# A change to a kernel

A Trainium2 kernel in raw Bass. Each change is traced through the code before it is run; then its result is given, and at the end why.

## The inputs

The reference program's inputs, by name, type and shape:

~~~text
x: float32 [16, 512, 128]
adj: float32 [16, 512, 512]
L0_gnn_eps: float32 [1]
L0_gnn_W1: float32 [128, 256]
L0_gnn_b1: float32 [256]
L0_gnn_W2: float32 [256, 128]
L0_gnn_b2: float32 [128]
L1_gnn_w_se: float32 [3, 128]
L1_gnn_b_se: float32 [3]
L1_gnn_conv1_w: float32 [128, 128, 1]
L1_gnn_bn1_g: float32 [128]
L1_gnn_bn1_b: float32 [128]
L1_gnn_bn1_m: float32 [128]
L1_gnn_bn1_v: float32 [128]
L1_gnn_conv2_w: float32 [128, 128, 17]
L1_gnn_bn2_g: float32 [128]
L1_gnn_bn2_b: float32 [128]
L1_gnn_bn2_m: float32 [128]
L1_gnn_bn2_v: float32 [128]
L1_gnn_w_msg: float32 [128, 128]
L1_gnn_b_msg: float32 [128]
L1_gnn_w_ih: float32 [384, 256]
L1_gnn_b_ih: float32 [384]
L1_gnn_w_hh: float32 [384, 128]
L1_gnn_b_hh: float32 [384]
L2_gnn_W: float32 [128, 128]
L2_gnn_a1: float32 [128]
L2_gnn_a2: float32 [128]
L2_gnn_g1: float32 [512]
L2_gnn_b1: float32 [512]
L2_gnn_g2: float32 [512]
L2_gnn_b2: float32 [512]
L2_gnn_g3: float32 [128]
L2_gnn_b3: float32 [128]
L3_gnn_W_w: float32 [128, 128]
L3_gnn_W_b: float32 [128]
L3_gnn_a_w: float32 [256]
L3_gnn_a_b: float32 [1]
~~~

## The kernel

This version passes the check below. Parts that the changes do not touch are left out, as marked.

~~~python
from contextlib import ExitStack
import numpy as np
import concourse.bass as bass
from concourse import mybir
P = 128
ALU = mybir.AluOpType
# ... lines 7 to 12 stand in the diff
RSQRT_MAGIC = float(0x5F3759DF)
RSQRT_STEPS = 11
# ... lines 15 to 20 left out
CI = {n: i for i, n in enumerate(COLS)}
ROWS = ["b2", "b_msg", "W_b"]
RI = {n: i for i, n in enumerate(ROWS)}
class Steps:
    def __init__(self, eng, sem, b, per_batch):
        self.eng, self.sem, self.base, self.per, self.k = eng, sem, b * per_batch, per_batch, 0
    def did(self, ins):
        ins.then_inc(self.sem, 1)
        self.k += 1
    def wait(self):
        self.eng.wait_ge(self.sem, self.base + self.k)
    def end(self):
        assert self.k == self.per, (self.k, self.per)
# ... lines 34 to 42 left out
        st.did(eng.scalar_tensor_tensor(out=tmp, in0=y, scalar=-0.5, in1=y, op0=ALU.mult, op1=ALU.mult))
# ... lines 44 to 46 left out
        st.did(eng.scalar_tensor_tensor(out=y, in0=tmp, scalar=1.5, in1=y, op0=ALU.add, op1=ALU.mult))
# ... lines 48 to 61 left out
def norm_root(pool, st, t, c15):
    for i in range(3):
# ... lines 64 to 69 left out
        st.did(pool.tensor_tensor(t.a[:, :], t.a[:, :], c15[:, :], ALU.add))
        st.wait()
        st.did(pool.tensor_tensor(t.y[:, :], t.y[:, :], t.a[:, :], ALU.mult))
    st.end()
def norm_apply(eng, sem, dst, src, t):
# ... lines 75 to 81 stand in the diff
    TAPS = conv2.shape[1]
    PAD = TAPS // 2
    BN = B * N
    with ExitStack() as ctx:
        def sb(name, shape, dt=F32):
            return ctx.enter_context(nc.sbuf_tensor(name, shape, dt))
        def sem(name):
            return ctx.enter_context(nc.semaphore(name))
        x2_dram = nc.dram_tensor("x2_dram", (B, P, C * D), F32).ap()
        wh_dram = nc.dram_tensor("wh_dram", (B, P, C * D), F32).ap()
        hp_dram = nc.dram_tensor("hp_dram", (B, P, N), F32).ap()
        ei_dram = nc.dram_tensor("ei_dram", (B, 1, N), F32).ap()
# ... lines 94 to 114 stand in the diff
        l3wt = sb("l3wt", [P, D])
        ident = sb("ident", [P, P])
# ... lines 117 to 121 left out
        bnsc = sb("bnsc", [P, 2])
        bnbi = sb("bnbi", [P, 2])
        half_b = sb("half_b", [P, 2])
# ... lines 125 to 150 stand in the diff
        E12 = sb("E12", [P, B, C, 2])
        c15 = sb("c15", [P, C])
# ... lines 153 to 156 left out
        na = norm_tiles("na")
        nb = norm_tiles("nb")
        lv = sb("lv", [P, C])
        lr = sb("lr", [P, C])
        lt = sb("lt", [P, C])
        ET = sb("ET", [B * C, P])
        e1 = sb("e1", [P, B * C])
        ejT = sb("ejT", [P, C, B])
        mb = sb("mb", [P, B])
        mtot = sb("mtot", [P, 1])
        e1c = sb("e1c", [P, B * C])
        vare = sb("vare", [P, 1])
        mbc = sb("mbc", [P, B])
        mj = sb("mj", [P, C])
        dj = sb("dj", [P, C, B])
        djq = sb("djq", [P, C, B])
        vj = sb("vj", [P, C])
# ... lines 174 to 180 stand in the diff
        st3 = sb("st3", [P, B, 6])
        mv3 = sb("mv3", [P, 2])
        a3 = sb("a3", [P, 4])
# ... lines 184 to 196 stand in the diff
        s_half = sem("s_half")
        s_agg = sem("s_agg")
        s_h0 = sem("s_h0")
        s_hid = sem("s_hid")
# ... lines 201 to 208 left out
        s_x1T = sem("s_x1T")
        s_s = sem("s_s")
        s_srow = sem("s_srow")
        s_slr = sem("s_slr")
        s_nsq = sem("s_nsq")
# ... lines 214 to 219 stand in the diff
        s_dist = sem("s_dist")
        s_exp = sem("s_exp")
        s_A = sem("s_A")
        s_cv = sem("s_cv")
        s_cvx = sem("s_cvx")
        s_xc = sem("s_xc")
        s_nmp = sem("s_nmp")
        s_xn = sem("s_xn")
        s_gate = sem("s_gate")
# ... lines 229 to 231 left out
        s_gru = sem("s_gru")
        s_n = sem("s_n")
        s_tv = sem("s_tv")
# ... lines 235 to 239 left out
        s_e = sem("s_e")
# ... lines 241 to 243 left out
        DIST = [6, 7, 1, 2]
        STAT3 = 1 + RSQRT_STEPS + 4
        STAT1 = 22 + RSQRT_STEPS
        PB = [4, 5, 6, 4]
# ... lines 248 to 255 stand in the diff
                iteration(i * 2 + 1, 1, False, False)
                iteration(i * 2 + 2, 0, False, False)
# ... lines 258 to 311 left out
        hT, x2l, elT, pT4, eT4, y3 = xT, xk, hidT[:, 0, :], hidT[:, 1, :], zT[:, 0, :], yk
        x3T = x1T[:, 0, :]
        hB = msg
        gB = whk
# ... lines 316 to 337 stand in the diff
            load_adj(0)
# ... lines 339 to 344 stand in the diff
            def store_wh(b):
                sp.wait_ge(s_whk, b + 1)
                sp.dma_start(wh_dram[b], whk[:].rearrange("p c d -> p (c d)")).then_inc(s_whst, 16)
            def sp_iteration(t, p, first, last):
# ... lines 349 to 351 left out
                if not first:
                    if not last:
                        sp.wait_ge(s_adj, 16 * (t + 1))
                        load_adj(t + 1)
                    store_x2(t - 1)
                    store_wh(t - 1)
# ... lines 358 to 363 stand in the diff
            sp.wait_ge(s_whst, 16 * B)
            sp.wait_ge(s_x2st, 16 * B)
            def load_ebc(b, p, s):
                sp.dma_start(ebc[p][:], ei_dram[b].broadcast_to((P, N))).then_inc(s, 16)
# ... lines 368 to 406 left out
            def fourth(t, ahead):
# ... lines 408 to 412 left out
                sp.dma_start(out[t].rearrange("(c p) d -> p c d", p=P), outk).then_inc(s_out, 16)
# ... lines 414 to 423 left out
        def _(pool):
            pool.wait_ge(s_w, 16 * N_WLOAD)
            pool.wait_ge(s_pre, PRE_STEPS)
            def make_xb(b):
                pool.wait_ge(s_x, 32 * (b + 1))
# ... lines 429 to 434 stand in the diff
                pool.tensor_scalar(msg[:], msg[:], 0.0, None, ALU.max).then_inc(s_msgr, 1)
            def root(n, b, tiles):
# ... lines 437 to 442 stand in the diff
                if not first:
# ... lines 444 to 451 stand in the diff
            def scores(t):
                for c in range(C):
                    pool.wait_ge(s_mC, C * t + c + 1)
                    if not isinstance(t, int):
# ... lines 456 to 459 left out
                    pool.tensor_scalar(zT[:, c, :], LT[:, c, :], c2[:, c:c + 1], d2[:, c:c + 1],
                                       ALU.mult, ALU.add).then_inc(s_z, 1)
# ... lines 462 to 471 left out
            def elu_sum(b):
# ... lines 473 to 475 left out
                pool.tensor_tensor(elT, eT4, pT4, ALU.add).then_inc(s_el, 1)
# ... lines 477 to 491 left out
        def _(act):
            act.wait_ge(s_w, 16 * N_WLOAD)
            act.wait_ge(s_pre, PRE_STEPS)
            def hidden(b):
                for h in range(2):
                    act.wait_ge(s_hid, 2 * b + h + 1)
                    if not (isinstance(b, int) and b == 0):
                        act.wait_ge(s_y, b)
                    act.activation(hidT[:, h, :], bank[3 + h][:], ACT.Relu,
                                   bias=col[:, CI["b1_0"] + h:CI["b1_0"] + h + 1]).then_inc(s_hidr, 1)
            def x1_t(b, p, old):
# ... lines 503 to 508 stand in the diff
                if not (isinstance(b, int) and b == 0):
                    act.wait_ge(s_e, b)
                act.copy(x2T[:], bank[5][:]).then_inc(s_x2T, 1)
# ... lines 512 to 530 stand in the diff
                    x2_t(t - 1)
# ... lines 532 to 546 stand in the diff
                act.wait_ge(s_gru, 6 * t + 2)
                act.activation(nT[:], nT[:], ACT.Tanh,
                               bias=col[:, CI["b_ih_n"]:CI["b_ih_n"] + 1]).then_inc(s_n, 1)
# ... lines 550 to 554 left out
            act.copy(ET[:], bank[0][0:B * C, 0:P]).then_inc(s_ETc, 1)
            def normed(b, p, c, s):
                act.activation(LT[:, c, :], ebc[p][:], ACT.Identity, bias=tt1[:, b, c:c + 1],
                               scale=s1[:, c:c + 1]).then_inc(s, 1)
# ... lines 559 to 576 left out
            def product_out(t):
# ... lines 578 to 581 left out
                act.copy(hpT[:], bank[7][:]).then_inc(s_hpe, 1)
# ... lines 583 to 612 left out
            def head(b, first):
# ... lines 614 to 616 left out
                act.copy(x3T, bank[1][:]).then_inc(s_x3T, 1)
            def head_e(b, p, old):
# ... lines 619 to 622 left out
                for k in range(2):
                    act.activation(fx[:, p, k, :], ef[:, :, k], ACT.Exp, bias=ec[:, k:k + 1]).then_inc(s_efx, 1)
            def fourth(t, p, first, last):
# ... lines 626 to 630 left out
                act.copy(numT, bank[3][:]).then_inc(s_numc, 1)
# ... lines 632 to 634 left out
                act.copy(denr[0:1, :], bank[4][0:1, :]).then_inc(s_denc, 1)
# ... lines 636 to 650 left out
        @block.vector
        def _(dve):
            pre = Steps(dve, s_pre, 0, PRE_STEPS)
# ... lines 654 to 667 stand in the diff
                                      col[:, CI["b_hh_r"]:CI["b_hh_r"] + 2], ALU.add))
            rsqrt(dve, pre, bnv[:], bnr[:], bnt[:], col[:, CI["bn1_v"]:CI["bn1_v"] + 2], LN_EPS)
            pre.did(dve.tensor_tensor(bnsc[:], bnr[:], col[:, CI["bn1_g"]:CI["bn1_g"] + 2], ALU.mult))
            pre.wait()
            pre.did(dve.tensor_tensor(bnt[:], bnsc[:], col[:, CI["bn1_m"]:CI["bn1_m"] + 2], ALU.mult))
            pre.wait()
# ... lines 674 to 676 left out
            dve.tensor_scalar(ec[:, 0:1], bank[7][:, 4:5], sc[:, 1:2], None, ALU.add).then_inc(s_half, 1)
            dve.tensor_copy(ec[:, 1:2], bank[7][:, 5:6]).then_inc(s_half, 1)
# ... lines 679 to 691 stand in the diff
                if not (isinstance(b, int) and b == 0):
                    dve.wait_ge(s_x1t, b)
                dve.tensor_tensor(yk[:], tok(bank[6]), xk[:], ALU.add).then_inc(s_ysb, 1)
                dve.wait_ge(s_ysb, b + 1)
                norm_stats(dve, Steps(dve, s_st[1], b, STAT_STEPS), yk, na)
# ... lines 697 to 699 left out
            def make_x2(b):
                dve.wait_ge(s_tv, b + 1)
# ... lines 702 to 708 left out
            def keep_wh(b):
                dve.wait_ge(s_wh, b + 1)
                if not (isinstance(b, int) and b == 0):
                    dve.wait_ge(s_whst, 16 * b)
                dve.tensor_copy(whk[:], tok(bank[7])).then_inc(s_whk, 1)
                dve.wait_ge(s_e, b + 1)
# ... lines 715 to 722 stand in the diff
                dve.tensor_tensor(msg[:], tok(bank[3]), row[:, RI["b_msg"]:RI["b_msg"] + 1, :].broadcast_to((P, C, D)),
# ... lines 724 to 733 stand in the diff
                    if c == 3 and not first:
# ... lines 735 to 751 stand in the diff
                st.did(dve.scalar_tensor_tensor(out=nT[:], in0=trT[:], scalar=1.0, in1=ghT[:],
                                                op0=ALU.add, op1=ALU.mult))
                st.wait()
                dve.wait_ge(s_gate, GATES * (t + 1))
                st.did(dve.scalar_tensor_tensor(out=nT[:], in0=nT[:], scalar=0.5, in1=bank[6][:],
# ... lines 757 to 765 left out
                if not first:
                    dve.wait_ge(s_tv, t)
# ... lines 768 to 829 left out
            with dve.Fori(0, B) as b:
                for c in range(C + 1):
                    if c < C:
                        leaky(b, c, s_lB, s_mB)
                    if c:
                        dve.wait_ge(s_mB, C * b + c)
                        dve.bn_stats(st2[:, c - 1, b, :], LT[:, c - 1, :]).then_inc(s_bB, 1)
# ... lines 837 to 846 left out
            dve.tensor_tensor(d2[:], col[:, CI["be2_0"]:CI["be2_0"] + C], d2[:], ALU.subtract).then_inc(s_st2, 1)
# ... lines 848 to 854 left out
            def third_rest(t):
                for c in range(C):
                    dve.wait_ge(s_pt, C * t + c + 1)
                    dve.tensor_tensor(PA[c], bank[PB[c]][:], adj[:, t, c, :], ALU.mult).then_inc(s_pa, 1)
# ... lines 859 to 866 left out
            def recip(t, c):
                dve.wait_ge(s_ex, C * t + c + 1)
                if not (isinstance(t, int) and t == 0):
                    dve.wait_ge(s_pn, C * t)
                dve.reciprocal(rrec[:, c:c + 1], rsum[:, c:c + 1]).then_inc(s_rr, 1)
# ... lines 872 to 877 stand in the diff
            third_rest(0)
# ... lines 879 to 902 left out
            def head(b):
                dve.wait_ge(s_et, b + 1)
                dve.wait_ge(s_x2l, 16 * (b + 1))
                dve.scalar_tensor_tensor(out=y3[:], in0=tok(bank[0]), scalar=-1.0, in1=x2l[:], op0=ALU.add,
                                         op1=ALU.add).then_inc(s_y3, 1)
# ... lines 908 to 912 left out
            def head_g(b, p, first):
                dve.wait_ge(s_h3, b + 1)
                dve.tensor_tensor(hB[:], tok(bank[2]), row[:, RI["W_b"]:RI["W_b"] + 1, :].broadcast_to((P, C, D)),
                                  ALU.add).then_inc(s_hb, 1)
# ... lines 917 to 922 left out
            def tail(t, p):
# ... lines 924 to 931 left out
                for c in range(C):
                    dve.scalar_tensor_tensor(out=y4[:, c, :], in0=tok(bank[5])[:, c, :], scalar=fw[:, 2, c:c + 1],
                                             in1=x3k[p][:, c, :], op0=ALU.mult, op1=ALU.add).then_inc(s_y4, 1)
# ... lines 935 to 962 left out
        @block.tensor
# ... lines 964 to 969 stand in the diff
                return ins
# ... lines 971 to 977 stand in the diff
            mm(bank[7][:, 4:6], AT[:, 0, 0:P], a34, True, True).then_inc(s_prep, 1)
            pe.wait_ge(s_pre, PRE_STEPS)
            pe.wait_ge(s_half, 4)
            def aggregate(b):
# ... lines 982 to 995 stand in the diff
                    pe.wait_ge(s_exp, C * (b - 1) + 1)
                for c in range(C):
                    for h in range(2):
                        ins = mm(bank[6][:, c * D:(c + 1) * D], hidT[:, h, c * P:(c + 1) * P], w2s[:, h, :],
                                 h == 0, h == 1)
                ins.then_inc(s_y, 1)
# ... lines 1002 to 1004 left out
            def turn_v(b):
                pe.wait_ge(s_gru, 6 * (b + 1))
                turn4(bank[5], vT).then_inc(s_tv, 1)
# ... lines 1008 to 1010 left out
            def third_in(b):
# ... lines 1012 to 1014 left out
                else:
                    pe.wait_ge(s_exp, C * (b + 1) + 3)
                for c in range(C):
                    ins = mm(bank[7][:, c * D:(c + 1) * D], x2T[:, c * P:(c + 1) * P], l2wt[:], True, True)
                ins.then_inc(s_wh, 1)
                for c in range(C):
                    ins = mm(bank[1][:, 2 * c:2 * c + 2], x2T[:, c * P:(c + 1) * P], v12[:], True, True)
# ... lines 1022 to 1045 stand in the diff
                    pe.wait_ge(s_gh, t)
                for c in range(C):
# ... lines 1048 to 1062 stand in the diff
                    turn_x2(t - 1)
                if not last:
                    y_rows(t + 1)
                conv(9, TAPS).then_inc(s_cv, 1)
                if not first:
                    third_in(t - 1)
                pe.wait_ge(s_A, C * (t + 1))
                pe.wait_ge(s_msgr, t + 1)
                for c in range(C):
                    ins = mm(bank[2][:], msg[:, c, :], AT[:, c, :], c == 0, c == C - 1)
                ins.then_inc(s_nmp, 1)
                if not last:
                    turn_x1(t + 1)
                if not first:
                    pe.wait_ge(s_whk, t)
# ... lines 1078 to 1097 stand in the diff
            iterations(pe, iteration)
            turn_v(B - 1)
# ... lines 1100 to 1102 left out
            mm(bank[1][:, 0:B * C], ones[:], e1[:], True, True).then_inc(s_mbp, 1)
            pe.transpose(bank[0][0:B * C, 0:P], e1[:], ident[:]).then_inc(s_ET, 1)
            pe.wait_ge(s_ps, 9)
            mm(bank[2][:, 0:B * C], ones[:], e1c[:], True, True).then_inc(s_vp, 1)
            def third_turn(t, first):
                for c in range(C):
# ... lines 1109 to 1111 left out
                    for k in range(C):
                        ins = pe.transpose(bank[c][:, k * P:(k + 1) * P], zT[:, k, c * P:(c + 1) * P], ident[:])
                    ins.then_inc(s_zt, 1)
            def third_turn_back(t, first):
                pe.wait_ge(s_pn, C * (t + 1))
                for c in range(C):
# ... lines 1118 to 1121 left out
                    for k in range(C):
                        ins = pe.transpose(bank[PB[c]][:, k * P:(k + 1) * P], PTs[k][:, c * P:(c + 1) * P], ident[:])
                    ins.then_inc(s_pt, 1)
            def third_product(t, first):
# ... lines 1126 to 1128 left out
                for c in range(C):
                    pe.wait_ge(s_pa, C * t + c + 1)
                    ins = mm(bank[7][:], whk[:, c, :], PA[c], c == 0, c == C - 1)
                ins.then_inc(s_hp, 1)
# ... lines 1133 to 1150 left out
            def head_h(b, first):
# ... lines 1152 to 1155 left out
                for c in range(C):
                    pe.matmul(bank[7][:, 2 * c:2 * c + 2], x3T[:, c * P:(c + 1) * P], v34[:], start=True, stop=True)
                    ins = mm(bank[2][:, c * D:(c + 1) * D], x3T[:, c * P:(c + 1) * P], l3wt[:], True, True)
                ins.then_inc(s_h3, 1)
            def tail_num(t, first):
# ... lines 1161 to 1164 left out
                for c in range(C):
                    ins = mm(bank[3][:], gB[:, c, :], adj[:, t, c, :], c == 0, c == C - 1)
                ins.then_inc(s_num, 1)
            def tail_den(t, p):
                for c in range(C):
                    ins = mm(bank[4][0:1, :], fx[:, p, 1, c:c + 1], adj[:, t, c, :], c == 0, c == C - 1)
                ins.then_inc(s_den, 1)
            def tail_turn(t, first):
# ... lines 1173 to 1177 left out
                for c in range(C):
                    ins = mm(bank[6][:, c:c + 1], denr[0:1, c * P:(c + 1) * P], ones[0:1, 0:1], True, True)
                ins.then_inc(s_dt, 1)
# ... lines 1181 to 1189 left out
                    head_h(t + 1, False)
            head_turn(0, True)
# ... lines 1192 to 1201 stand in the diff
    cols = {"g3": a["L2_gnn_g3"], "b3": a["L2_gnn_b3"], "a1": a["L2_gnn_a1"], "a2": a["L2_gnn_a2"],
            "l3_a1": a["L3_gnn_a_w"][:D], "l3_a2": a["L3_gnn_a_w"][D:], "W_b": a["L3_gnn_W_b"]}
    for i, v in enumerate(parts(a["L0_gnn_b1"], 2)):
        cols[f"b1_{i}"] = v
# ... lines 1206 to 1211 left out
    for new, old in (("g1", "g1"), ("be1", "b1"), ("g2", "g2"), ("be2", "b2")):
        for i, v in enumerate(parts(a[f"L2_gnn_{old}"], N // P)):
            cols[f"{new}_{i}"] = v
    arrays = {
        "x_tok": a["x"], "x_fm": a["x"].transpose(0, 2, 1), "adj_t": a["adj"].transpose(0, 2, 1),
        "w1": a["L0_gnn_W1"], "w2": a["L0_gnn_W2"],
# ... lines 1218 to 1224 stand in the diff
        "ident_in": np.eye(P, dtype=np.float32),
    }
    arrays = {k: np.ascontiguousarray(v) for k, v in arrays.items()}
# ... lines 1228 to 1234 left out
~~~

## The check

Each version is built for the chip and then run in the instruction-level simulator with its race detector on. The run must end, and the outputs must be finite and agree with the reference within bounds. A version can fail by a data race, a semaphore race, a deadlock, NaN or inf, wrong values, a read of memory that it has not written, or a refusal by the build. The simulator fills memory that was never written with NaN and refuses most reads of bytes that still belong to an earlier tile.

## Change 1, to the kernel above

~~~diff
--- before.py
+++ after.py
@@ -7,6 +7,7 @@
 ACT = mybir.ActivationFunctionType
 AX = mybir.AxisListType
 F32 = mybir.dt.float32
+F32R = mybir.dt.float32r
 I32 = mybir.dt.int32
 LN_EPS = 1e-5
 SLOPE = 0.2
@@ -75,7 +76,7 @@
     for c in range(4):
         eng.tensor_scalar(dst[:, c, :], src[:, c, :], t.mv[:, c, 0:1], t.y[:, c:c + 1],
                           ALU.subtract, ALU.mult).then_inc(sem, 1)
-def build(nc, x_tok, x_fm, adj_t, w1, w2, cols, rows, scal, b_se, w_se, conv1, conv2, w_msg, w_ih, w_hh,
+def build(nc, x_tok, x_fm, adj_t, w1, w2, cols, rows, scal, masks, w_se, conv1, conv2, w_msg, w_ih, w_hh,
           l2_w, l2_wt, l3_w, l3_wt, ident_in, out):
     B, N, D = x_tok.shape
     C = N // P
@@ -94,21 +95,40 @@
         bank = [ctx.enter_context(nc.psum_tensor(f"bank{i}", [P, 512], F32)) for i in range(8)]
         def tok(t):
             return t[:, :].rearrange("p (c d) -> p c d", c=C)
+        def pair(name, shape):
+            return tmp.enter_context(nc.sbuf_tensor(name + "_hi", shape, F32R)), \
+                tmp.enter_context(nc.sbuf_tensor(name + "_lo", shape, F32R))
+        with ExitStack() as tmp:
+            w1p = pair("w1", [P, 2 * D])
+            conv1p = pair("conv1", [P, D])
+            conv2p = pair("conv2", [P, TAPS, D])
+            wihp = pair("wih", [P, 2, 3 * D])
+            whhp = pair("whh", [P, 3 * D])
+            w2s = tmp.enter_context(nc.sbuf_tensor("w2s", [P, 2, D], F32))
+            wmsg = tmp.enter_context(nc.sbuf_tensor("wmsg", [P, D], F32))
+        WSLOTS = 4
+        RING = B - WSLOTS
+        def adj_slot(b):
+            return (b + RING - WSLOTS) % RING + WSLOTS
         adj = sb("adj", [P, B, C, N])
+        with ExitStack() as tmp:
+            h0p = pair("h0", [P, N])
+            x1p = [pair(f"x1_{i}", [P, N]) for i in range(2)]
+            c1p = pair("c1", [P, N + 2 * PAD])
+            xcp = pair("xc", [P, N])
+            xnp_ = pair("xn", [P, N])
+            Rt = tmp.enter_context(nc.sbuf_tensor("Rt", [P, N], F32R))
+            Lt = tmp.enter_context(nc.sbuf_tensor("Lt", [P, N], F32R))
+        zT = sb("zT", [P, C, N])
+        PTs = [sb(f"PT{i}", [P, N]) for i in range(C)]
+        ebc = [sb(f"ebc{i}", [P, N]) for i in range(2)]
+        outk_ = sb("outk", [P, C, D])
+        st2_ = sb("st2", [P, C, B, 6])
         xk = sb("xk", [P, C, D])
         xT = sb("xT", [P, N])
-        w1s = sb("w1s", [P, 2 * D])
-        w2s = sb("w2s", [P, 2, D])
         col = sb("col", [P, len(COLS)])
         row = sb("row", [P, len(ROWS), D])
         sc = sb("sc", [P, 2])
-        bse = sb("bse", [3, 1])
-        wse = sb("wse", [P, 3])
-        conv1s = sb("conv1s", [P, D])
-        conv2s = sb("conv2s", [P, TAPS, D])
-        wmsg = sb("wmsg", [P, D])
-        wih = sb("wih", [P, 2, 3 * D])
-        whh = sb("whh", [P, 3 * D])
         l2w = sb("l2w", [P, D])
         l2wt = sb("l2wt", [P, D])
         l3w = sb("l3w", [P, D])
@@ -125,26 +145,20 @@
         v12 = sb("v12", [P, 2])
         v34 = sb("v34", [P, 2])
         ec = sb("ec", [P, 2])
-        negsel = sb("negsel", [64, 1])
-        h0T = sb("h0T", [P, N])
+        wse = sb("wse", [P, 64])
+        mask = sb("mask", [P, 7])
+        Sx = sb("Sx", [P, N])
         hidT = sb("hidT", [P, 2, N])
         yk = sb("yk", [P, C, D])
         x1T = sb("x1T", [P, 2, N])
-        c1T = sb("c1T", [P, N + 2 * PAD])
-        SR = sb("SR", [64, N])
-        SL = sb("SL", [64, N])
-        nsq = sb("nsq", [P, C])
         zero = sb("zero", [P, 1])
         gate = sb("gate", [P, 1])
         msg = sb("msg", [P, C, D])
         AT = sb("AT", [P, C, N])
-        xcT = sb("xcT", [P, N])
-        xnT = sb("xnT", [P, N])
         trT = sb("trT", [P, N])
         tzT = sb("tzT", [P, N])
         ghT = sb("ghT", [P, N])
         nT = sb("nT", [P, N])
-        vT = sb("vT", [P, N])
         x2k = sb("x2k", [P, C, D])
         x2T = sb("x2T", [P, N])
         whk = sb("whk", [P, C, D])
@@ -174,7 +188,7 @@
         s1 = sb("s1", [P, C])
         t1 = sb("t1", [P, C, B])
         tt1 = sb("tt1", [P, B, C])
-        st2 = c1T[:, 0:C * B * 6].rearrange("p (c b s) -> p c b s", c=C, b=B)
+        st2 = st2_
         mv2 = sb("mv2", [P, C, 2])
         c2 = sb("c2", [P, C])
         d2 = sb("d2", [P, C])
@@ -184,13 +198,17 @@
         nmax = sb("nmax", [P, C])
         rsum = sb("rsum", [P, C])
         rrec = sb("rrec", [P, C])
-        ebc = [h0T, vT]
+        h0T = x2T
+        c1T = nT
+        xcT = trT
+        vT = ghT
         LT = AT
-        zT = conv2s[:, 0:C * C, :].rearrange("p (c k) d -> p c (k d)", c=C)
-        PTs = [xcT, xnT, trT, tzT]
         hpT = nT
+        SE = slice(64, P)
         s_w = sem("s_w")
         s_adj = sem("s_adj")
+        s_adj2 = sem("s_adj2")
+        s_split = sem("s_split")
         s_x = sem("s_x")
         s_pre = sem("s_pre")
         s_prep = sem("s_prep")
@@ -214,6 +232,11 @@
         s_nsqc = sem("s_nsqc")
         s_c1 = sem("s_c1")
         s_c1T = sem("s_c1T")
+        s_c1l = sem("s_c1l")
+        s_x1l = sem("s_x1l")
+        s_h0p = sem("s_h0p")
+        s_xcl = sem("s_xcl")
+        s_xnl = sem("s_xnl")
         s_msg = sem("s_msg")
         s_msgb = sem("s_msgb")
         s_msgr = sem("s_msgr")
@@ -248,8 +271,9 @@
         PA = [yk[:].rearrange("p c d -> p (c d)"), x2k[:].rearrange("p c d -> p (c d)"), x1T[:, 0, :], x1T[:, 1, :]]
         block = ctx.enter_context(nc.Block())
         N_WLOAD = 17
-        PRE_STEPS = 9 + 3 + RSQRT_STEPS + 4
+        PRE_STEPS = 7 + 3 + RSQRT_STEPS + 4
         GATES = 4
+        S_STEPS = 7
         def iterations(eng, iteration):
             iteration(0, 0, True, False)
             with eng.Fori(0, (B - 2) // 2) as i:
@@ -316,22 +340,31 @@
         numT = x1T[:, 1, :]
         fx = sb("fx", [P, 2, 2, C])
         fw = sb("fw", [P, 3, C])
-        denr = h0T
+        denr = PTs[0]
         y4 = AT[:, 1, :].rearrange("p (c d) -> p c d", c=C)
-        outk = AT[:, 0, :].rearrange("p (c d) -> p c d", c=C)
+        outk = outk_[:, :, :]
         x3k = [x2k, AT[:, 2, :].rearrange("p (c d) -> p c d", c=C)]
+        def raw(at, n):
+            return adj[:, WSLOTS:WSLOTS + 2].rearrange("p s c n -> p (s c n)")[:, at:at + n]
+        SPLITS = ((w1p, 0), (conv1p, 2 * D), (whhp, 3 * D), (wihp, 6 * D), (conv2p, 12 * D))
+        def flat_of(t):
+            return t[:, :] if len(t.shape) == 2 else t[:, :, :].rearrange("p a b -> p (a b)")
+        def hi_size(t):
+            return int(np.prod(t.shape[1:]))
         @block.sync
         def _(sp):
-            for dst, src in ((w1s[:], w1), (w2s[:], w2.rearrange("(h p) d -> p h d", p=P)), (col[:], cols),
-                             (bse[:], b_se), (wse[:], w_se), (conv1s[:], conv1), (conv2s[:], conv2),
-                             (wmsg[:], w_msg), (wih[:], w_ih.rearrange("(q p) g -> p q g", p=P)),
-                             (whh[:], w_hh), (l2w[:], l2_w), (l2wt[:], l2_wt), (l3wt[:], l3_wt),
-                             (l3w[:], l3_w), (ident[:], ident_in),
+            for dst, src in ((raw(0, 2 * D), w1), (raw(2 * D, D), conv1), (raw(3 * D, 3 * D), w_hh),
+                             (raw(6 * D, 6 * D).rearrange("p (q g) -> p q g", q=2),
+                              w_ih.rearrange("(q p) g -> p q g", p=P)),
+                             (raw(12 * D, TAPS * D).rearrange("p (k d) -> p k d", d=D), conv2),
+                             (w2s[:], w2.rearrange("(h p) d -> p h d", p=P)), (col[:], cols),
+                             (mask[SE, :], masks), (wse[:], w_se), (wmsg[:], w_msg),
+                             (l2w[:], l2_w), (l2wt[:], l2_wt), (l3wt[:], l3_wt), (l3w[:], l3_w), (ident[:], ident_in),
                              (row[:, :, :], rows.rearrange("(a r) d -> a r d", a=1).broadcast_to((P, len(ROWS), D))),
                              (sc[:, :], scal.rearrange("(a r) -> a r", a=1).broadcast_to((P, 2)))):
                 sp.dma_start(dst, src).then_inc(s_w, 16)
             def load_adj(b):
-                sp.dma_start(adj[:, b], adj_t[b].rearrange("(c p) i -> p c i", p=P)).then_inc(s_adj, 16)
+                sp.dma_start(adj[:, adj_slot(b)], adj_t[b].rearrange("(c p) i -> p c i", p=P)).then_inc(s_adj, 16)
             def load_x(b):
                 sp.dma_start(xk[:], x_tok[b].rearrange("(c p) d -> p c d", p=P)).then_inc(s_x, 16)
                 sp.dma_start(xT[:], x_fm[b]).then_inc(s_x, 16)
@@ -339,6 +372,7 @@
             load_x(0)
             sp.wait_ge(s_adj, 16)
             load_adj(1)
+            sp.wait_ge(s_split, 2 * len(SPLITS))
             def store_x2(b):
                 sp.wait_ge(s_ln2, C * (b + 1))
                 sp.dma_start(x2_dram[b], x2k[:].rearrange("p c d -> p (c d)")).then_inc(s_x2st, 16)
@@ -358,6 +392,9 @@
             iterations(sp, sp_iteration)
             store_x2(B - 1)
             store_wh(B - 1)
+            sp.wait_ge(s_gate, GATES * B)
+            for b in range(WSLOTS):
+                sp.dma_start(adj[:, b], adj_t[b].rearrange("(c p) i -> p c i", p=P)).then_inc(s_adj2, 16)
             sp.wait_ge(s_ETc, 1)
             sp.dma_start(ei_dram.rearrange("b a (c p) -> (b a c) p", p=P), ET[:]).then_inc(s_eist, 16)
             sp.wait_ge(s_eist, 16)
@@ -429,6 +466,14 @@
                 pool.wait_ge(s_agg, b + 1)
                 pool.tensor_tensor(xk[:], xk[:], row[:, RI["b2"]:RI["b2"] + 1, :].broadcast_to((P, C, D)),
                                    ALU.add).then_inc(s_xb, 1)
+            def x1_low(b, p):
+                pool.wait_ge(s_x1T, 2 * (b + 1))
+                pool.tensor_tensor(x1p[p][1][:], x1T[:, p, :], x1p[p][0][:].bitcast(F32),
+                                   ALU.subtract).then_inc(s_x1l, 1)
+            def c1_low(b):
+                pool.wait_ge(s_c1T, 2 * (b + 1))
+                pool.tensor_tensor(c1p[1][:, PAD:PAD + N], c1T[:], c1p[0][:, PAD:PAD + N].bitcast(F32),
+                                   ALU.subtract).then_inc(s_c1l, 1)
             def relu_msg(b):
                 pool.wait_ge(s_msgb, b + 1)
                 pool.tensor_tensor(gate[:], zero[:], zero[:], ALU.add)
@@ -437,6 +482,7 @@
                 pool.wait_ge(s_st[n], STAT_STEPS * (b + 1))
                 norm_root(pool, Steps(pool, s_rt[n], b, ROOT_STEPS), tiles, c15)
             def iteration(t, p, first, last):
+                c1_low(t)
                 relu_msg(t)
                 if not last:
                     make_xb(t + 1)
@@ -444,8 +490,10 @@
                     root(2, t - 1, nb)
                 if not last:
                     root(1, t + 1, na)
+                    x1_low(t + 1, 1 - p)
             make_xb(0)
             root(1, 0, na)
+            x1_low(0, 0)
             iterations(pool, iteration)
             root(2, B - 1, nb)
             pool.wait_ge(s_st2, 1)
@@ -503,6 +551,7 @@
                 act.wait_ge(s_x1t, b + 1)
                 if old:
                     act.wait_ge(s_gru, 6 * (b - 1))
+                act.copy(x1p[p][0][:], bank[3][:]).then_inc(s_x1T, 1)
                 act.copy(x1T[:, p, :], bank[3][:]).then_inc(s_x1T, 1)
             def x2_t(b):
                 act.wait_ge(s_x2t, b + 1)
@@ -512,19 +561,21 @@
             def iteration(t, p, first, last):
                 act.wait_ge(s_s, t + 1)
                 if not first:
-                    act.wait_ge(s_dist, C * t)
-                act.activation(SR[0:3, :], bank[1][0:3, :], ACT.Identity, bias=bse[:, 0:1]).then_inc(s_srow, 1)
+                    act.wait_ge(s_slr, S_STEPS * t)
+                act.activation(Sx[SE, :], bank[1][SE, :], ACT.Identity, bias=mask[SE, 0:1]).then_inc(s_srow, 1)
                 act.wait_ge(s_c1, t + 1)
                 if not first:
                     act.wait_ge(s_cv, t)
-                act.activation(c1T[:, PAD:PAD + N], bank[2][:], ACT.Relu, bias=bnbi[:, 0:1],
+                    act.wait_ge(s_gru, 6 * t)
+                act.activation(c1p[0][:, PAD:PAD + N], bank[2][:], ACT.Relu, bias=bnbi[:, 0:1],
                                scale=bnsc[:, 0:1]).then_inc(s_c1T, 1)
+                act.activation(c1T[:], bank[2][:], ACT.Relu, bias=bnbi[:, 0:1],
+                               scale=bnsc[:, 0:1]).then_inc(s_c1T, 1)
                 for c in range(C):
                     act.wait_ge(s_dist, C * t + c + 1)
-                    act.wait_ge(s_nsqc, t + 1)
                     if not first:
                         act.wait_ge(s_nmp, t)
-                    act.activation(AT[:, c, :], bank[DIST[c]][:], ACT.Exp, bias=nsq[:, c:c + 1]).then_inc(s_exp, 1)
+                    act.activation(AT[:, c, :], bank[DIST[c]][:], ACT.Exp).then_inc(s_exp, 1)
                 if not last:
                     hidden(t + 1)
                 if not first:
@@ -532,15 +583,19 @@
                 act.wait_ge(s_cvx, t + 1)
                 if not first:
                     act.wait_ge(s_gate, GATES * t)
+                act.activation(xcp[0][:], xcT[:], ACT.Relu, bias=bnbi[:, 1:2]).then_inc(s_xc, 1)
                 act.activation(xcT[:], xcT[:], ACT.Relu, bias=bnbi[:, 1:2]).then_inc(s_xc, 1)
                 act.wait_ge(s_nmp, t + 1)
-                act.copy(xnT[:], bank[2][:]).then_inc(s_xn, 1)
+                act.copy(xnp_[0][:], bank[2][:]).then_inc(s_xn, 1)
                 if not last:
                     x1_t(t + 1, 1 - p, not first)
                 act.wait_ge(s_gate, GATES * t + 1)
+                if not first:
+                    act.wait_ge(s_tv, t)
                 act.activation(ghT[:], bank[7][:], ACT.Identity,
                                bias=col[:, CI["b_hh_n"]:CI["b_hh_n"] + 1]).then_inc(s_gh, 1)
                 act.wait_ge(s_gate, GATES * t + 2)
+                act.wait_ge(s_xcl, t + 1)
                 act.activation(trT[:], bank[4][:], ACT.Tanh, bias=half_b[:, 0:1], scale=0.5).then_inc(s_tr, 1)
                 act.wait_ge(s_gate, GATES * t + 3)
                 act.activation(tzT[:], bank[5][:], ACT.Tanh, bias=half_b[:, 1:2], scale=0.5).then_inc(s_tz, 1)
@@ -654,14 +709,11 @@
             pre.did(dve.memset(ones[:], 1.0))
             pre.did(dve.memset(zero[:], 0.0))
             pre.did(dve.memset(c15[:], 1.5))
-            pre.did(dve.memset(SL[:], 0.0))
-            pre.did(dve.memset(SR[:], 0.0))
-            pre.did(dve.memset(c1T[:], 0.0))
-            pre.did(dve.memset(negsel[:], 0.0))
+            for h in c1p:
+                pre.did(dve.memset(h[:, 0:PAD].bitcast(F32), 0.0))
+                pre.did(dve.memset(h[:, PAD + N:].bitcast(F32), 0.0))
+            dve.wait_ge(s_w, 16 * N_WLOAD)
             pre.wait()
-            pre.did(dve.memset(SL[32:35, :], -1.0))
-            pre.did(dve.memset(negsel[32:35, :], -1.0))
-            dve.wait_ge(s_w, 16 * N_WLOAD)
             pre.did(dve.tensor_scalar(eps1[:], sc[:, 0:1], 1.0, None, ALU.add))
             pre.did(dve.tensor_scalar(AT[:, 0, 0:P], ones[:], col[:, CI["W_b"]:CI["W_b"] + 1], None, ALU.mult))
             pre.did(dve.tensor_tensor(half_b[:], col[:, CI["b_ih_r"]:CI["b_ih_r"] + 2],
@@ -679,13 +731,28 @@
             pre.did(dve.tensor_tensor(bnbi[:], col[:, CI["bn1_b"]:CI["bn1_b"] + 2], bnt[:], ALU.subtract))
             pre.did(dve.tensor_scalar(half_b[:], half_b[:], 0.5, None, ALU.mult))
             pre.end()
+            n = 0
+            for (hi, lo), at in SPLITS:
+                w = raw(at, hi_size(hi))
+                hi, lo = flat_of(hi), flat_of(lo)
+                n += 1
+                dve.tensor_copy(hi, w).then_inc(s_split, 1)
+                dve.wait_ge(s_split, n)
+                n += 1
+                dve.tensor_tensor(lo, w, hi.bitcast(F32), ALU.subtract).then_inc(s_split, 1)
             def make_h0(b):
                 dve.wait_ge(s_agg, b + 1)
                 dve.wait_ge(s_x, 32 * (b + 1))
                 if not (isinstance(b, int) and b == 0):
                     dve.wait_ge(s_hid, 2 * b)
+                if not (isinstance(b, int) and b < 2):
+                    dve.wait_ge(s_e, b - 1)
                 dve.scalar_tensor_tensor(out=h0T[:], in0=xT[:], scalar=eps1[:, 0:1], in1=bank[4][:],
                                          op0=ALU.mult, op1=ALU.add).then_inc(s_h0, 1)
+                dve.wait_ge(s_h0, b + 1)
+                dve.tensor_copy(h0p[0][:], h0T[:]).then_inc(s_h0p, 1)
+                dve.wait_ge(s_h0p, 2 * b + 1)
+                dve.tensor_tensor(h0p[1][:], h0T[:], h0p[0][:].bitcast(F32), ALU.subtract).then_inc(s_h0p, 1)
             def make_x1(b):
                 dve.wait_ge(s_y, b + 1)
                 dve.wait_ge(s_xb, b + 1)
@@ -715,8 +782,23 @@
                 dve.tensor_copy(E12[:, b], bank[1][:, 0:2 * C].rearrange("p (c k) -> p c k", c=C)).then_inc(s_ec, 1)
             def iteration(t, p, first, last):
                 dve.wait_ge(s_srow, t + 1)
-                dve.tensor_scalar(SL[0:3, :], SR[0:3, :], 2.0, None, ALU.mult).then_inc(s_slr, 1)
-                dve.tensor_tensor(SR[32:35, :], SR[0:3, :], SR[0:3, :], ALU.mult).then_inc(s_slr, 1)
+                if not first:
+                    dve.wait_ge(s_dist, C * t)
+                st = Steps(dve, s_slr, t, S_STEPS)
+                st.did(dve.tensor_tensor(Sx[96:P, :], Sx[96:P, :], Sx[96:P, :], ALU.mult))
+                st.wait()
+                st.did(dve.tensor_copy(Rt[SE, :], Sx[SE, :]))
+                st.wait()
+                st.did(dve.tensor_tensor(Lt[SE, :], Sx[SE, :], Rt[SE, :].bitcast(F32), ALU.subtract))
+                for side, k in ((Rt, 1), (Lt, 4)):
+                    st.wait()
+                    st.did(dve.tensor_scalar(Sx[SE, :], Rt[SE, :].bitcast(F32), mask[SE, k:k + 1],
+                                             mask[SE, k + 2:k + 3], ALU.mult, ALU.add))
+                    st.wait()
+                    st.did(dve.scalar_tensor_tensor(out=side[0:64, :], in0=Lt[SE, :].bitcast(F32),
+                                                    scalar=mask[SE, k + 1:k + 2], in1=Sx[SE, :],
+                                                    op0=ALU.mult, op1=ALU.add))
+                st.end()
                 dve.wait_ge(s_msg, t + 1)
                 if not first:
                     dve.wait_ge(s_nmp, t)
@@ -724,10 +806,6 @@
                                   ALU.add).then_inc(s_msgb, 1)
                 if not last:
                     make_h0(t + 1)
-                dve.wait_ge(s_nsq, t + 1)
-                if not first:
-                    dve.wait_ge(s_exp, C * t)
-                dve.tensor_copy(nsq[:], bank[0][:, 0:C]).then_inc(s_nsqc, 1)
                 if not first:
                     make_x2(t - 1)
                 for c in range(C):
@@ -735,17 +813,21 @@
                         finish_x2(t - 1)
                     dve.wait_ge(s_exp, C * t + c + 1)
                     dve.wait_ge(s_adj, 16 * (t + 1))
-                    dve.tensor_tensor(AT[:, c, :], AT[:, c, :], adj[:, t, c, :], ALU.mult).then_inc(s_A, 1)
+                    dve.tensor_tensor(AT[:, c, :], AT[:, c, :], adj[:, adj_slot(t), c, :], ALU.mult).then_inc(s_A, 1)
                 if not last:
                     make_x1(t + 1)
                     finish_x1(t + 1)
                 if not first:
                     keep_wh(t - 1)
                 dve.wait_ge(s_cv, t + 1)
-                if not first:
-                    dve.wait_ge(s_gate, GATES * t)
                 dve.scalar_tensor_tensor(out=xcT[:], in0=bank[0][:], scalar=bnsc[:, 1:2], in1=x1T[:, p, :],
                                          op0=ALU.mult, op1=ALU.add).then_inc(s_cvx, 1)
+                dve.wait_ge(s_xc, 2 * (t + 1))
+                if not first:
+                    dve.wait_ge(s_gate, GATES * t)
+                dve.tensor_tensor(xcp[1][:], xcT[:], xcp[0][:].bitcast(F32), ALU.subtract).then_inc(s_xcl, 1)
+                dve.wait_ge(s_xn, t + 1)
+                dve.tensor_tensor(xnp_[1][:], bank[2][:], xnp_[0][:].bitcast(F32), ALU.subtract).then_inc(s_xnl, 1)
                 st = Steps(dve, s_gru, t, 6)
                 dve.wait_ge(s_gh, t + 1)
                 dve.wait_ge(s_tr, t + 1)
@@ -872,6 +954,7 @@
                 if c < 2:
                     dve.wait_ge(s_rr, C * t + c + 1)
                     dve.tensor_scalar(PTs[c][:], PTs[c][:], rrec[:, c:c + 1], None, ALU.mult).then_inc(s_pn, 1)
+            dve.wait_ge(s_adj2, 16 * WSLOTS)
             third_leaky(0, False)
             third_max(0, True)
             third_leaky(1, True)
@@ -964,6 +1047,10 @@
         def _(pe):
             def mm(out_, w, x, start, stop):
                 return pe.matmul(out_, w, x, start=start, stop=stop)
+            def mm3(out_, w, x, start, stop):
+                pe.matmul(out_, w[0], x[0], start=start, stop=False)
+                pe.matmul(out_, w[0], x[1], start=False, stop=False)
+                return pe.matmul(out_, w[1], x[0], start=False, stop=stop)
             def turn4(dst, src):
                 for c in range(C):
                     ins = pe.transpose(dst[:, c * P:(c + 1) * P], src[:, c * P:(c + 1) * P], ident[:])
@@ -971,7 +1058,7 @@
             def flat(t):
                 return t[:].rearrange("p c d -> p (c d)")
             pe.wait_ge(s_w, 16 * N_WLOAD)
-            pe.wait_ge(s_pre, 9 + 2)
+            pe.wait_ge(s_pre, 7 + 2)
             a34 = col[:, CI["l3_a1"]:CI["l3_a1"] + 2]
             mm(bank[7][:, 0:2], l2w[:], col[:, CI["a1"]:CI["a1"] + 2], True, True)
             mm(bank[7][:, 2:4], l3w[:], a34, True, True)
@@ -982,14 +1069,15 @@
                 pe.wait_ge(s_adj, 16 * (b + 1))
                 pe.wait_ge(s_x, 32 * (b + 1))
                 for c in range(C):
-                    ins = mm(bank[4][:], xk[:, c, :], adj[:, b, c, :], c == 0, c == C - 1)
+                    ins = mm(bank[4][:], xk[:, c, :], adj[:, adj_slot(b), c, :], c == 0, c == C - 1)
                 ins.then_inc(s_agg, 1)
             def hid(b):
-                pe.wait_ge(s_h0, b + 1)
+                pe.wait_ge(s_h0p, 2 * (b + 1))
                 if not (isinstance(b, int) and b == 0):
                     pe.wait_ge(s_msgb, b)
                 for h in range(2):
-                    mm(bank[3 + h][:], w1s[:, h * D:(h + 1) * D], h0T[:], True, True).then_inc(s_hid, 1)
+                    hs = slice(h * D, (h + 1) * D)
+                    mm3(bank[3 + h][:], [w[:, hs] for w in w1p], [x[:] for x in h0p], True, True).then_inc(s_hid, 1)
             def y_rows(b):
                 pe.wait_ge(s_hidr, 2 * (b + 1))
                 if not (isinstance(b, int) and b == 0):
@@ -1022,24 +1110,21 @@
                 ins.then_inc(s_e, 1)
             def iteration(t, p, first, last):
                 xT1 = x1T[:, p, :]
-                pe.wait_ge(s_x1T, t + 1)
-                mm(bank[1][0:3, :], wse[:], xT1, True, True).then_inc(s_s, 1)
-                if not first:
-                    pe.wait_ge(s_xn, t)
-                mm(bank[2][:], conv1s[:], xT1, True, True).then_inc(s_c1, 1)
+                x1 = [x[:] for x in x1p[p]]
+                pe.wait_ge(s_x1T, 2 * (t + 1))
+                mm(bank[1][SE, :], wse[:], xT1, True, True).then_inc(s_s, 1)
                 for c in range(C):
                     ins = mm(bank[3][:, c * D:(c + 1) * D], xT1[:, c * P:(c + 1) * P], wmsg[:], True, True)
                 ins.then_inc(s_msg, 1)
+                pe.wait_ge(s_x1l, t + 1)
+                if not first:
+                    pe.wait_ge(s_xnl, t)
+                mm3(bank[2][:], [w[:] for w in conv1p], x1, True, True).then_inc(s_c1, 1)
                 if not last:
                     if not first:
                         pe.wait_ge(s_tr, t)
                     aggregate(t + 1)
-                pe.wait_ge(s_slr, 2 * (t + 1))
-                if not first:
-                    pe.wait_ge(s_cvx, t)
-                for c in range(C):
-                    ins = mm(bank[0][:, c:c + 1], SR[:, c * P:(c + 1) * P], negsel[:], True, True)
-                ins.then_inc(s_nsq, 1)
+                pe.wait_ge(s_slr, S_STEPS * (t + 1))
                 if not first:
                     turn_v(t - 1)
                     pe.wait_ge(s_gru, 6 * t)
@@ -1048,15 +1133,17 @@
                     if c == 2:
                         pe.wait_ge(s_srow, t + 1)
                     if c == 3:
-                        pe.wait_ge(s_c1T, t + 1)
-                    mm(bank[DIST[c]][:], SL[:, c * P:(c + 1) * P], SR[:], True, True).then_inc(s_dist, 1)
+                        pe.wait_ge(s_c1T, 2 * (t + 1))
+                    mm(bank[DIST[c]][:], Lt[0:64, c * P:(c + 1) * P], Rt[0:64, :], True, True).then_inc(s_dist, 1)
                 if not last:
                     hid(t + 1)
-                pe.wait_ge(s_c1T, t + 1)
-                pe.wait_ge(s_nsqc, t + 1)
+                pe.wait_ge(s_c1l, t + 1)
+                if not first:
+                    pe.wait_ge(s_cvx, t)
                 def conv(k0, k1):
                     for k in range(k0, k1):
-                        ins = mm(bank[0][:], conv2s[:, k, :], c1T[:, k:k + N], k == 0, k == TAPS - 1)
+                        ins = mm3(bank[0][:], [w[:, k, :] for w in conv2p], [x[:, k:k + N] for x in c1p],
+                                  k == 0, k == TAPS - 1)
                     return ins
                 conv(0, 9)
                 if not first:
@@ -1078,20 +1165,23 @@
                     pe.wait_ge(s_x2T, t)
                 else:
                     pe.wait_ge(s_exp, C)
-                mm(bank[7][:], whh[:, 2 * D:3 * D], xT1, True, True).then_inc(s_gate, 1)
-                pe.wait_ge(s_xc, t + 1)
-                pe.wait_ge(s_xn, t + 1)
+                mm3(bank[7][:], [w[:, 2 * D:3 * D] for w in whhp], x1, True, True).then_inc(s_gate, 1)
                 if not last:
                     pe.wait_ge(s_hidr, 2 * (t + 2))
                     pe.wait_ge(s_ysb, t + 2)
+                def gate_part(g, w, x, start, stop):
+                    gs = slice(g * D, (g + 1) * D)
+                    return mm3(bank[4 + g][:], [v[:, gs] for v in w], x, start, stop)
+                for g in range(2):
+                    gate_part(g, whhp, x1, True, False)
+                pe.wait_ge(s_xcl, t + 1)
                 for g in range(3):
-                    o = bank[4 + g][:]
-                    gs = slice(g * D, (g + 1) * D)
-                    if g < 2:
-                        mm(o, whh[:, gs], xT1, True, False)
-                    mm(o, wih[:, 0, gs], xcT[:], g == 2, False)
-                    mm(o, wih[:, 1, gs], xnT[:], False, True).then_inc(s_gate, 1)
+                    gate_part(g, [w[:, 0, :] for w in wihp], [x[:] for x in xcp], g == 2, False)
+                pe.wait_ge(s_xnl, t + 1)
+                for g in range(3):
+                    gate_part(g, [w[:, 1, :] for w in wihp], [x[:] for x in xnp_], False, True).then_inc(s_gate, 1)
             aggregate(0)
+            pe.wait_ge(s_split, 2 * len(SPLITS))
             hid(0)
             y_rows(0)
             turn_x1(0)
@@ -1192,10 +1282,30 @@
             head_turn_x3(0, 0)
             head_h(0, True)
             iterations(pe, fourth)
+def s_columns(w_se):
+    out = np.zeros((w_se.shape[1], 64), w_se.dtype)
+    for block in (0, 32):
+        for m in range(12):
+            out[:, block + m] = w_se[m % 3]
+    return out
+def distance_rows(b_se, factors):
+    out = np.zeros((64, 7), b_se.dtype)
+    for block in (0, 32):
+        for m in range(12):
+            out[block + m, 0] = b_se[m % 3]
+    out[:, 1:] = factors
+    return out
 def kernel(**inputs):
     import concourse.bacc as bacc
     from concourse.bass_utils import run_bass_kernel_spmd
     a = {k: np.asarray(v) for k, v in inputs.items()}
+    factors = np.zeros((64, 6), np.float32)
+    for d in range(3):
+        for part in range(4):
+            factors[3 * part + d] = [part % 2 == 0, part % 2, 0, 2 * (part < 2), 2 * (part > 1), 0]
+        for part in range(2):
+            factors[32 + 3 * part + d] = [part == 0, part, 0, 0, 0, -1]
+            factors[38 + 3 * part + d] = [0, 0, -1, part == 0, part, 0]
     B, N, D = a["x"].shape
     def parts(v, n):
         return [v[i * P:(i + 1) * P] for i in range(n)]
@@ -1218,7 +1328,7 @@
         "cols": np.stack([cols[c] for c in COLS], axis=1),
         "rows": np.stack([a["L0_gnn_b2"], a["L1_gnn_b_msg"], a["L3_gnn_W_b"]]),
         "scal": np.concatenate([a["L0_gnn_eps"], a["L3_gnn_a_b"]]),
-        "b_se": a["L1_gnn_b_se"].reshape(-1, 1), "w_se": a["L1_gnn_w_se"].T,
+        "masks": distance_rows(a["L1_gnn_b_se"], factors), "w_se": s_columns(a["L1_gnn_w_se"]),
         "conv1": a["L1_gnn_conv1_w"][:, :, 0].T, "conv2": a["L1_gnn_conv2_w"].transpose(1, 2, 0),
         "w_msg": a["L1_gnn_w_msg"].T, "w_ih": a["L1_gnn_w_ih"].T, "w_hh": a["L1_gnn_w_hh"].T,
         "l2_w": a["L2_gnn_W"], "l2_wt": a["L2_gnn_W"].T, "l3_w": a["L3_gnn_W_w"], "l3_wt": a["L3_gnn_W_w"].T,
~~~

### Trace

1. The diff, in order.
 - F32R is added, and `build` takes `masks`.
 - `pair` allocates hi/lo buffers inside `tmp`. A first `with ExitStack() as tmp` holds the weights, then `adj` follows. A second `tmp` holds h0p, x1p, c1p, xcp, xnp_, Rt, Lt. Then zT, PTs, ebc, outk_, st2_, xk, xT, col, row are allocated.
 - Sx, mask and a 64-wide wse replace SR/SL/nsq. h0T, c1T, xcT, vT become aliases of x2T, nT, trT, ghT.
 - New semaphores: s_adj2, s_split, s_c1l, s_x1l, s_h0p, s_xcl, s_xnl.
 - PRE_STEPS loses 2, and S_STEPS = 7.
 - Sync stages raw weights in `adj` slots 4 and 5, uses `adj_slot`, and reloads slots 0-3 at the end.
 - Pool gains x1_low and c1_low. Activation writes hi copies. Vector splits weights, h0 and the distance rows.
 - Tensor gains `mm3`, distance matmuls on `Lt` and `Rt`, and reordered gates. The host builds masks.

2. Sizes. `bank[4][:]` is 512 wide and holds N columns, so N = 512. Four DIST entries give C = 4, and `xk[:, c, :]` as a weight gives D = 128. The old `st2 = c1T[:, 0:C * B * 6]` bounds 24B by 512 + 2·PAD. The staging view holds two slots, 4096 floats, so 12·128 + 128·TAPS ≤ 4096 and TAPS ≤ 20. PAD is therefore at most 10, and B ≤ 22.

3. First overlay: do the weight pairs stay inside slots 0-3? With TAPS = 17: 2048 (w1) + 1024 (conv1) + 17408 (conv2) + 6144 (wih) + 3072 (whh) + 1024 + 512 = 31232 bytes, against 4·8192 = 32768. They fit for that value. TAPS itself is set by an input.

4. Ring, taking B = 16: RING = 12. `adj_slot(0)` = (0+12-4)%12+4 = 12, `adj_slot(1)` = 13, `adj_slot(4)` = 4, `adj_slot(12)` = 12 again. The raw area is slots 4 and 5, so load_adj(0) and load_adj(1) do not touch it, and later loads follow `sp.wait_ge(s_split, 2 * len(SPLITS))`. At B = 16 this closes. The reload of slots 0-3 follows `sp.wait_ge(s_gate, GATES * B)`, after the last weight read on the in-order Tensor engine.

5. Second overlay: do the tiles allocated after it cover its whole extent? The temporaries, bytes per partition with PAD = 8:
 - h0p 4096, x1p 8192 (12288), c1p 2·528·4 = 4224 (16512), xcp 4096 (20608), xnp_ 4096 (24704).
 - Rt occupies 24704-26752 and Lt 26752-28800.
 The tiles allocated after the stack closes:
 - zT 8192, PTs 8192 (16384), ebc 4096 (20480), outk_ 2048 (22528), st2_ 4·16·6·4 = 1536 (24064).
 The region has 4736 bytes left, and the next allocations are `xk = sb("xk", ...)` and `xT`. xk takes 24064-26112, xT 26112-28160, and col starts at 28160. Even B = 22 makes st2_ only 2112 bytes. So Rt shares bytes with xk and xT, and Lt with xT, col and what follows.

6. Could xk and xT be dead while Rt and Lt are live? No. `load_x` fills xk and xT for every batch, `aggregate(b)` reads `xk[:, c, :]` on Tensor, and `make_h0` reads `xT`. Rt and Lt are written in every iteration, partitions 64-127 by the split and 0-63 by `side[0:64, :]`.

7. Ordering in iteration 0. Vector writes Rt after `dve.wait_ge(s_srow, t + 1)`, that is s_srow ≥ 1. Tensor runs `aggregate(1)` after `s_adj` ≥ 32 and `s_x` ≥ 64, and only afterwards meets `pe.wait_ge(s_slr, S_STEPS * (t + 1))`. Nothing printed orders Vector's Rt writes against Tensor's reads of xk. The second load_x is a DMA into the same bytes; its own waits are in left-out lines, but the consumer read is already unordered. The Trainium skill's overview states that engines run in parallel and that unsynchronised access to one memory is a hazard. This is a data race from the first iteration.

8. Distance operands are otherwise legal: `wse` has 64 columns, so bank[1][64:128] is a 64-partition output starting at a quadrant; Sx[96:P] starts at 96. Vector's two-input ops take both inputs from 64 or both from 96. Each step after the first waits on s_slr; the steps count 1+1+1+2+2 = 7 = S_STEPS. The masks give 2·s_i·s_j through four hi/lo products, and -s² through the -1 rows.

9. PRE_STEPS: ones, zero, c15 and four c1p edge memsets make 7, matching `7 + 2` on Tensor. The edges are initialised, and the middle is written each iteration.

10. h0T is now x2T, with a new wait in make_h0: `dve.wait_ge(s_e, b - 1)` for b ≥ 2. s_e rises once per `third_in`, to b+1 after `third_in(b)`, as `keep_wh` (`s_e, b + 1`) agrees. At t = 1 Vector calls make_h0(2) and waits for s_e ≥ 1, which needs third_in(0). On Tensor, iteration 1 runs `hid(t + 1)` = hid(2) before the convolution and before `third_in(t - 1)`. hid(2) waits for `s_h0p` ≥ 6, which only make_h0(2) supplies. Tensor waits on Vector and Vector on Tensor. In addition, make_x2(0), which third_in(0) needs, follows make_h0(2) on Vector. No first-iteration call raises s_e. This is a deadlock at iteration 1.

11. Remaining aliases.
 - c1T = nT: Activation waits `s_gru, 6 * t` before writing. The gate matmuls follow s_c1l, so nT is rewritten after c1_low has read it.
 - xcT = trT: the tanh waits `s_xcl, t + 1`, after xcp's low part read xcT.
 - vT = ghT: Activation waits `s_tv, t` before writing ghT.
 These close.

12. PSUM groups. `mm3` starts bank[0] only at k = 0 and stops at TAPS-1. Gate groups in banks 4 and 5 start once each and bank 6 starts at g = 2, so each start clears its own bank. bank[2] is read for xnp_ low before conv1 through `s_xnl, t`. These close too.

13. Ranking. Two faults stand. The deadlock of step 10 arises in iteration 1. The overlap of step 5 arises in iteration 0, where Rt writes and xk reads have no order between them, so a race detector meets it first. The race rests on the allocator reusing freed bytes in sequence, which the weight/adj overlay also relies on. The forecast is a data race, with deadlock as the alternative if that overlap is not reported on the way.

Verdict before the run: it fails with a data race (chance of passing: 3 in 100).

### Result

The version failed with a data race.

~~~text
RaceCondition: Single-core race (core 0)
WRITE(Rt) without proper synchronization with prior op READ(xk) which is PE instruction #35, but this WRITE is only synchronized with PE instructions through #26.
Prior Instruction I-3399 :  PE Matmult out=[dt.float32@bank4_set:[[512, 128], [1, 512]]] in=[dt.float32@adj_set+27136:[[32768, 128], [1, 512]], dt.float32@xk_set+128:[[512, 128], [1, 128]]] start_tensor_calc=False stop_tensor_calc=False tile_size=(128, 128) tile_position=(0, 0) 
Current Instruction I-1873 : DVE TensorCopy wait:S[s_slr]>=1 out=[dt.float32r@Rt_set+32768:[[512, 64], [1, 512]]] in=[dt.float32@Sx_set+32768:[[512, 64], [1, 512]]]  update:S[s_slr]++1
~~~

## Trying a fix

Step 5 found it, with steps 6 and 7: DVE's `Rt` write at `s_slr` 1 hits bytes of `xk`, read by PE #35 but synchronised only through #26. `Lt`, and a 640-byte tail of `xnp_`, need cover too. Step 10's `s_e` wait is mended alongside.

~~~diff
--- before.py
+++ after.py
@@ -118,6 +118,4 @@
             xcp = pair("xc", [P, N])
             xnp_ = pair("xn", [P, N])
-            Rt = tmp.enter_context(nc.sbuf_tensor("Rt", [P, N], F32R))
-            Lt = tmp.enter_context(nc.sbuf_tensor("Lt", [P, N], F32R))
         zT = sb("zT", [P, C, N])
         PTs = [sb(f"PT{i}", [P, N]) for i in range(C)]
@@ -125,4 +123,5 @@
         outk_ = sb("outk", [P, C, D])
         st2_ = sb("st2", [P, C, B, 6])
+        denr = sb("denr", [P, N])
         xk = sb("xk", [P, C, D])
         xT = sb("xT", [P, N])
@@ -156,4 +155,7 @@
         msg = sb("msg", [P, C, D])
         AT = sb("AT", [P, C, N])
+        with ExitStack() as tmp:
+            Rt = tmp.enter_context(nc.sbuf_tensor("Rt", [P, N], F32R))
+            Lt = tmp.enter_context(nc.sbuf_tensor("Lt", [P, N], F32R))
         trT = sb("trT", [P, N])
         tzT = sb("tzT", [P, N])
@@ -341,5 +343,4 @@
         fx = sb("fx", [P, 2, 2, C])
         fw = sb("fw", [P, 3, C])
-        denr = PTs[0]
         y4 = AT[:, 1, :].rearrange("p (c d) -> p c d", c=C)
         outk = outk_[:, :, :]
@@ -747,5 +748,5 @@
                     dve.wait_ge(s_hid, 2 * b)
                 if not (isinstance(b, int) and b < 2):
-                    dve.wait_ge(s_e, b - 1)
+                    dve.wait_ge(s_e, b - 2)
                 dve.scalar_tensor_tensor(out=h0T[:], in0=xT[:], scalar=eps1[:, 0:1], in1=bank[4][:],
                                          op0=ALU.mult, op1=ALU.add).then_inc(s_h0, 1)
~~~

`Rt` and `Lt` now lie under `trT` and `tzT`, idle from the previous GRU steps until the convolution and gates, which follow the distance matmuls. A separate 2048-byte `denr` covers the end of `xnp_`; at B = 16 and TAPS = 17 the total stays below the old kernel's. `b - 2` counts `third_in(b - 3)`, the last earlier reader of `x2T`. Left-out waits and late-phase overlays remain the risk, so passing is likelier than not. Chance of passing: 69 in 100.

The patched version passed the check.

The run confirms that the recorded race is gone and that no other fault shows; it was not run on a chip. The patch cures the overlap and keeps the split arithmetic. It gives up `denr` sharing `PTs[0]`, for 2048 bytes of its own. The deadlock never showed in a run, and no run tested its edit alone. `b - 2` adds no order: in the iteration before, `keep_wh(b - 3)` already waited for that count.

## Why change 1 failed

Bytes of a closed `ExitStack` go to whatever is allocated next, so the later users have to be idle while the temporaries live. `zT` through `st2_` are late tiles and are; `xk` and `xT` are refilled for each batch. Before the change `SR`, `SL` and `xk` each had bytes of their own.

The read at column block c = 1 is the first to clash: block c = 0 ends at 24576, which is below `Rt` for any PAD above 0.

A chip would be harmed: the code gives two live tensors the same bytes, and the Trainium skill's architecture overview calls unsynchronised access to one memory a real hazard.

The trace in hindsight. The forecast was right. Step 5 decided it with the byte sums, and step 7 with the missing order.

Step 5 left out that `xk` also overlaps the low half of `xnp_` (22656-24704) by 640 bytes. Its sums took PAD = 8 as an example; B = 16 is settled by the message's row of 32768 elements, 16·2048.

Step 10's deadlock was not seen in a run but follows from the printed lines. The patched version asks for a count one lower, which the iteration before has reached. The overlay of weights and adjacency in steps 3 and 4 stands in the patched version.

To carry over. When temporaries are freed for later tensors to overlay, add up the temporaries' extent and the late-phase tensors placed over them in bytes. Any shortfall puts the next tensors on the temporaries, which is a fault where both hold values still needed at the same time.
